# layer2: how the two bias vectors reach the output PSUM banks, with the loads, semaphores and set-up that go with them

A Trainium2 kernel in raw Bass, reviewed for correctness before it was run.

## The reference

~~~python
import numpy as np
import jax
import jax.numpy as jnp
def _softmax(x, axis=-1):
    return jax.nn.softmax(x, axis=axis)
def _gelu(x):
    return jax.nn.gelu(x, approximate=True)
def _silu(x):
    return jax.nn.silu(x)
def _sigmoid(x):
    return jax.nn.sigmoid(x)
def _layernorm(x, axis=-1, eps=1e-05):
    m = jnp.mean(x, axis=axis, keepdims=True)
    v = jnp.var(x, axis=axis, keepdims=True)
    return (x - m) / jnp.sqrt(v + eps)
def _scatter_add(tgt, idx, src, axis=0):
    return tgt.at[idx].add(src)
def _segment_sum(src, seg, n):
    return jax.ops.segment_sum(src, seg, n)
kernel_name = 'mk_gnn_preln_d4_gnn_r32_01146f'
def setup_inputs(seed: int=0):
    np.random.seed(seed)
    _w = jnp.asarray
    def _rec_inputs():
        import jax
        import jax.numpy as jnp
        _gk = jax.random.key(seed)
        x = -8.776e-05 + 1 * jax.random.normal(jax.random.fold_in(_gk, 1), (10000, 512), jnp.float32)
        src = jax.random.randint(jax.random.fold_in(_gk, 2), (10000,), 0, 10000, jnp.int32)
        dst = jnp.minimum((10000 * jax.random.uniform(jax.random.fold_in(_gk, 3), (10000,)) ** 2.0).astype(jnp.int32), 9999)
        _o = jnp.argsort(dst, stable=True)
        src = src[_o]
        dst = dst[_o]
        return (x, src, dst)
    x, src, dst = _rec_inputs()
    def _L0_gnn_setup():
        import jax, jax.numpy as jnp
        import numpy as np
        N_NODES = 10000
        def gnn_layer(x, W, b, src, dst):
            h = x @ W.T + b
            msgs = h[src]
            agg = jax.ops.segment_sum(msgs, dst, num_segments=N_NODES)
            return jax.nn.relu(agg)
        key = jax.random.key(seed)
        ks = jax.random.split(key, 6)
        d_in, d_hid, d_out = (512, 512, 512)
        E = 5000
        x = jax.random.normal(ks[0], (N_NODES, d_in), dtype=jnp.float32)
        edge_index = jax.random.randint(ks[1], (2, E), 0, N_NODES, dtype=jnp.int64)
        s_in = 1.0 / np.sqrt(d_in)
        s_hid = 1.0 / np.sqrt(d_hid)
        W1 = jax.random.uniform(ks[2], (d_hid, d_in), jnp.float32, -s_in, s_in)
        b1 = jax.random.uniform(ks[3], (d_hid,), jnp.float32, -s_in, s_in)
        W2 = jax.random.uniform(ks[4], (d_out, d_hid), jnp.float32, -s_hid, s_hid)
        b2 = jax.random.uniform(ks[5], (d_out,), jnp.float32, -s_hid, s_hid)
        return {'x': x, 'edge_index': edge_index, 'W1': W1, 'b1': b1, 'W2': W2, 'b2': b2}
    _L0_gnn_all = _L0_gnn_setup()
    _L0_gnn_in = {k: v for k, v in _L0_gnn_all.items() if k in ('W1', 'b1', 'W2', 'b2')}
    del _L0_gnn_all
    def _L1_gnn_setup():
        import jax, jax.numpy as jnp
        import numpy as np
        N, D, E = (50000, 512, 12500)
        LN_EPS = 1e-05
        key = jax.random.key(seed)
        ks = jax.random.split(key, 8)
        x = jax.random.normal(ks[0], (N, D), dtype=jnp.float32)
        edge_index = jax.random.randint(ks[1], (2, E), 0, N, dtype=jnp.int64)
        s = 1.0 / np.sqrt(D)
        W1 = jax.random.uniform(ks[2], (D, D), jnp.float32, -s, s)
        b1 = jax.random.uniform(ks[3], (D,), jnp.float32, -s, s)
        W2 = jax.random.uniform(ks[4], (D, D), jnp.float32, -s, s)
        b2 = jax.random.uniform(ks[5], (D,), jnp.float32, -s, s)
        eps = jnp.zeros((), dtype=jnp.float32)
        gamma = jnp.ones((D,), dtype=jnp.float32)
        beta = jnp.zeros((D,), dtype=jnp.float32)
        return {'x': x, 'edge_index': edge_index, 'eps': eps, 'W1': W1, 'b1': b1, 'W2': W2, 'b2': b2, 'gamma': gamma, 'beta': beta}
    _L1_gnn_all = _L1_gnn_setup()
    _L1_gnn_in = {k: v for k, v in _L1_gnn_all.items() if k in ('eps', 'W1', 'b1', 'W2', 'b2', 'gamma', 'beta')}
    del _L1_gnn_all
    def _L2_gnn_setup():
        import jax, jax.numpy as jnp
        import numpy as np
        N_NODES = 10000
        N_EDGES = 5000
        DIM = 512
        LN_EPS = 1e-05
        key = jax.random.key(seed)
        ks = jax.random.split(key, 6)
        scale = 1.0 / np.sqrt(DIM)
        h = jax.random.normal(ks[0], (N_NODES, DIM), dtype=jnp.float32)
        edge_index = jax.random.randint(ks[1], (2, N_EDGES), 0, N_NODES, dtype=jnp.int32)
        W_self = jax.random.normal(ks[2], (DIM, DIM), dtype=jnp.float32) * scale
        b_self = jnp.zeros((DIM,), dtype=jnp.float32)
        W_neigh = jax.random.normal(ks[3], (DIM, DIM), dtype=jnp.float32) * scale
        b_neigh = jnp.zeros((DIM,), dtype=jnp.float32)
        ln_gamma = jnp.ones((DIM,), dtype=jnp.float32)
        ln_beta = jnp.zeros((DIM,), dtype=jnp.float32)
        return {'h': h, 'edge_index': edge_index, 'W_self': W_self, 'b_self': b_self, 'W_neigh': W_neigh, 'b_neigh': b_neigh, 'ln_gamma': ln_gamma, 'ln_beta': ln_beta}
    _L2_gnn_all = _L2_gnn_setup()
    _L2_gnn_in = {k: v for k, v in _L2_gnn_all.items() if k in ('W_self', 'b_self', 'W_neigh', 'b_neigh', 'ln_gamma', 'ln_beta')}
    del _L2_gnn_all
    def _L3_gnn_setup():
        import jax, jax.numpy as jnp
        import numpy as np
        N_NODES = 10000
        N_EDGES = 5000
        D_FEAT = 512
        OUT_CH = 512
        key = jax.random.key(seed)
        k1, k2, k3, k4 = jax.random.split(key, 4)
        x = jax.random.normal(k1, (N_NODES, D_FEAT), dtype=jnp.float32)
        edge_index = jax.random.randint(k2, (N_EDGES, 2), 0, N_NODES, dtype=jnp.int64)
        W = jax.random.normal(k3, (OUT_CH, 2 * D_FEAT), dtype=jnp.float32) / np.sqrt(2 * D_FEAT)
        b = jax.random.normal(k4, (OUT_CH,), dtype=jnp.float32) * 0.01
        return {'x': x, 'edge_index': edge_index, 'num_local_nodes': N_NODES, 'W': W, 'b': b}
    _L3_gnn_all = _L3_gnn_setup()
    _L3_gnn_in = {k: v for k, v in _L3_gnn_all.items() if k in ('W', 'b')}
    del _L3_gnn_all
    return {'x': x, 'src': src, 'dst': dst, 'L0_gnn_W1': _L0_gnn_in['W1'], 'L0_gnn_b1': _L0_gnn_in['b1'], 'L0_gnn_W2': _L0_gnn_in['W2'], 'L0_gnn_b2': _L0_gnn_in['b2'], 'L1_gnn_eps': _L1_gnn_in['eps'], 'L1_gnn_W1': _L1_gnn_in['W1'], 'L1_gnn_b1': _L1_gnn_in['b1'], 'L1_gnn_W2': _L1_gnn_in['W2'], 'L1_gnn_b2': _L1_gnn_in['b2'], 'L1_gnn_gamma': _L1_gnn_in['gamma'], 'L1_gnn_beta': _L1_gnn_in['beta'], 'L2_gnn_W_self': _L2_gnn_in['W_self'], 'L2_gnn_b_self': _L2_gnn_in['b_self'], 'L2_gnn_W_neigh': _L2_gnn_in['W_neigh'], 'L2_gnn_b_neigh': _L2_gnn_in['b_neigh'], 'L2_gnn_ln_gamma': _L2_gnn_in['ln_gamma'], 'L2_gnn_ln_beta': _L2_gnn_in['ln_beta'], 'L3_gnn_W': _L3_gnn_in['W'], 'L3_gnn_b': _L3_gnn_in['b']}
def reference(x, src, dst, L0_gnn_W1, L0_gnn_b1, L0_gnn_W2, L0_gnn_b2, L1_gnn_eps, L1_gnn_W1, L1_gnn_b1, L1_gnn_W2, L1_gnn_b2, L1_gnn_gamma, L1_gnn_beta, L2_gnn_W_self, L2_gnn_b_self, L2_gnn_W_neigh, L2_gnn_b_neigh, L2_gnn_ln_gamma, L2_gnn_ln_beta, L3_gnn_W, L3_gnn_b):
    import jax
    import jax.numpy as jnp
    def _L0_gnn_ref(x, edge_index, W1, b1, W2, b2):
        import jax, jax.numpy as jnp
        import numpy as np
        N_NODES = 10000
        def gnn_layer(x, W, b, src, dst):
            h = x @ W.T + b
            msgs = h[src]
            agg = jax.ops.segment_sum(msgs, dst, num_segments=N_NODES)
            return jax.nn.relu(agg)
        src, dst = (edge_index[0], edge_index[1])
        h = gnn_layer(x, W1, b1, src, dst)
        out = gnn_layer(h, W2, b2, src, dst)
        return out
    def _L1_gnn_ref(x, edge_index, eps, W1, b1, W2, b2, gamma, beta):
        import jax, jax.numpy as jnp
        import numpy as np
        N, D, E = (50000, 512, 12500)
        LN_EPS = 1e-05
        i, j = (edge_index[0], edge_index[1])
        agg = jax.ops.segment_sum(x[j], i, num_segments=x.shape[0])
        h = (1.0 + eps) * x + agg
        h = jax.nn.relu(h @ W1.T + b1)
        h = h @ W2.T + b2
        mu = jnp.mean(h, axis=-1, keepdims=True)
        var = jnp.var(h, axis=-1, keepdims=True)
        out = (h - mu) * jax.lax.rsqrt(var + LN_EPS) * gamma + beta
        return out
    def _L2_gnn_ref(h, edge_index, W_self, b_self, W_neigh, b_neigh, ln_gamma, ln_beta):
        import jax, jax.numpy as jnp
        import numpy as np
        N_NODES = 10000
        N_EDGES = 5000
        DIM = 512
        LN_EPS = 1e-05
        n = h.shape[0]
        src = edge_index[0]
        dst = edge_index[1]
        msg = h[dst] @ W_neigh.T + b_neigh
        neigh = jax.ops.segment_sum(msg, src, num_segments=n)
        deg = jax.ops.segment_sum(jnp.ones(src.shape, h.dtype), src, num_segments=n)
        deg = jnp.maximum(deg, 1.0)
        neigh = neigh / deg[:, None]
        out = jax.nn.relu(h @ W_self.T + b_self + neigh)
        x = h + out
        mean = jnp.mean(x, axis=-1, keepdims=True)
        var = jnp.mean(jnp.square(x - mean), axis=-1, keepdims=True)
        return (x - mean) * jax.lax.rsqrt(var + LN_EPS) * ln_gamma + ln_beta
    def _L3_gnn_ref(x, edge_index, num_local_nodes, W, b):
        import jax, jax.numpy as jnp
        import numpy as np
        N_NODES = 10000
        N_EDGES = 5000
        D_FEAT = 512
        OUT_CH = 512
        src = edge_index[:, 0]
        tgt = edge_index[:, 1]
        x_i = x[src]
        x_j = x[tgt]
        x_ij = jnp.concatenate([x_i, x_j], axis=1)
        m_ij = jax.nn.relu(x_ij @ W.T + b)
        out = jax.ops.segment_sum(m_ij, src, num_segments=num_local_nodes)
        return out
    edge_index = jnp.stack([src, dst])
    edge_index_t = jnp.stack([src, dst], axis=1)
    h = jnp.maximum(_layernorm(x, axis=-1), 0.0)
    x = x + _L0_gnn_ref(h, edge_index, L0_gnn_W1, L0_gnn_b1, L0_gnn_W2, L0_gnn_b2)
    h = jnp.maximum(_layernorm(x, axis=-1), 0.0)
    x = x + _L1_gnn_ref(h, edge_index, L1_gnn_eps, L1_gnn_W1, L1_gnn_b1, L1_gnn_W2, L1_gnn_b2, L1_gnn_gamma, L1_gnn_beta)
    h = jnp.maximum(_layernorm(x, axis=-1), 0.0)
    x = x + _L2_gnn_ref(h, edge_index, L2_gnn_W_self, L2_gnn_b_self, L2_gnn_W_neigh, L2_gnn_b_neigh, L2_gnn_ln_gamma, L2_gnn_ln_beta)
    h = jnp.maximum(_layernorm(x, axis=-1), 0.0)
    x = x + _L3_gnn_ref(h, edge_index_t, 10000, L3_gnn_W, L3_gnn_b)
    return x
_drawn_inputs = setup_inputs
def setup_inputs(seed=0):
    import zlib
    import numpy as np
    out = dict(_drawn_inputs(seed))
    spreads = {'L1_gnn_gamma': (1.0, 0.2),
     'L1_gnn_beta': (0.0, 0.1),
     'L2_gnn_b_self': (0.0, 0.1),
     'L2_gnn_b_neigh': (0.0, 0.273),
     'L2_gnn_ln_gamma': (1.0, 0.2),
     'L2_gnn_ln_beta': (0.0, 0.1)}
    factors = {'L0_gnn_b1': 3.186, 'L3_gnn_b': 8.0}
    for name, (base, spread) in spreads.items():
        noise = np.random.default_rng([zlib.crc32(name.encode()), seed]).standard_normal(out[name].shape)
        drawn = base * np.exp(spread * noise) if base else spread * noise
        out[name] = jnp.asarray(drawn.astype(out[name].dtype))
    for name, factor in factors.items():
        out[name] = (out[name] * factor).astype(out[name].dtype)
    return out
~~~

## The kernel before

This version passed the check below.

Parts that the change does not touch are left out, as marked.

~~~python
from contextlib import ExitStack, contextmanager
import concourse.bass as bass
from concourse import mybir
P = 128
D = 512
C = D // P
EXT = 520
SCALE, BIAS = D, D + 1
SEL = P + 4
SAME, CONT, OPEN, LASTKEY = P, P + 1, P + 2, P + 3
LN_EPS = 1e-5
NOWHERE = 1 << 20
NODES = 10000
F32, F32R, BF16 = mybir.dt.float32, mybir.dt.float32r, mybir.dt.bfloat16
I32, I16 = mybir.dt.int32, mybir.dt.int16
ALU = mybir.AluOpType
ACT = mybir.ActivationFunctionType
AX = mybir.AxisListType
class Tile:
    def __init__(self, k, j, unroll):
        self.k, self.j, self.unroll = k, j, unroll
        self.t = k * unroll + j if j else k * unroll
# ... lines 23 to 47 left out
class Env:
# ... lines 49 to 51 left out
    def sb(self, name, shape, dt):
        return self.ctx.enter_context(self.nc.sbuf_tensor(self.prefix + name, shape, dt))
    def ring(self, name, n, shape, dt):
        return [self.sb(f"{name}{i}", shape, dt) for i in range(n)]
    def ps(self, name, shape, dt=F32):
        return self.ctx.enter_context(self.nc.psum_tensor(self.prefix + name, shape, dt))
    def sem(self, name):
        self.semaphores.append(self.nc.alloc_semaphore(self.prefix + name))
# ... lines 60 to 69 left out
def prepare_orders(nc, io, g):
    NT, N = g.NT, g.N
    KEYS = ("D", "S")
    g.same, g.cont = g.keylast, g.keyprev
    g.ownerc, g.unused, g.ownerdram = g.lastc, g.minus_prev, g.lastdram
    g.sorted = {k: nc.dram_tensor("edges" + k, [N + 3 * P, 4], F32, kind="Internal").ap() for k in KEYS}
    g.xs = [nc.dram_tensor(f"rows{n}", [N + 1, EXT], F32, kind="Internal").ap() for n in range(1, 4)]
# ... lines 77 to 81 left out
    with ExitStack() as ctx:
# ... lines 83 to 120 left out
        q_zero = nc.alloc_semaphore("q_zero")
        with ExitStack() as c1:
            pcount = {k: c1.enter_context(nc.psum_tensor("p_pcount" + k, [P, 512], F32)) for k in KEYS}
            ptr = c1.enter_context(nc.psum_tensor("p_ptr", [P, 512], F32))
            pstart = c1.enter_context(nc.psum_tensor("p_pstart", [P, 512], F32))
            HOT = 8
# ... lines 127 to 222 left out
        U, R = 8, 8
        with ExitStack() as c2:
# ... lines 225 to 240 left out
            RX = 10
# ... lines 242 to 245 left out
            GR = NT // U
# ... lines 247 to 741 left out
def layer0(nc, io, g, second):
    NT, N = g.NT, g.N
    U = 4
    GR = NT // U
    QUAD, RING = 8, 16 if second else 4
    LATE = 2
    if not second:
        g.hold2 = ExitStack()
        g.qrow16 = g.hold2.enter_context(nc.sbuf_tensor("qrow16", [NT, N], I16))
    qrow16 = g.qrow16
    with ExitStack() as ctx:
# ... lines 753 to 758 left out
        G = e.ring("G", U, [P, D if second else EXT], F32)
# ... lines 760 to 764 left out
        LAST = ((NT - 8, 4), (NT - 4, 2), (NT - 2, 2))
        ln = Norm(e, "ln", True, QUAD, LAST) if second else None
        W = None if second else Weights(nc, e, g, [(1, io.L0_W2), (2, io.L1_W1), (3, io.L1_W2)])
# ... lines 768 to 866 left out
        def _(act):
# ... lines 868 to 907 left out
            def preset(T):
# ... lines 909 to 912 left out
                nc.scalar.activation(psum_o[s][:, :], brow[:, :], ACT.Identity,
                                     scale=g.degcol[:, bass.ds(T.t, 1)]).then_inc(s_preset, 1)
            def relu(T):
                s, r = T.slot(2), T.slot(U)
                act.wait_ge(s_biased, T.t + 1)
                wait(act, s_put[r], 16 * T.use(U))
                nc.scalar.activation(rows[:, r, :], psum_o[s][:, :], ACT.Relu).then_inc(s_rows, 1)
            def body(i):
                for u in range(U):
# ... lines 922 to 931 left out
            if second:
                act.wait_ge(s_const, 4)
                straight(GR, 1, 1, body)
            else:
                straight(GR, 1, 1, body, between=lambda i: W.high_part(act, i))
        @block.vector
        def _(dve):
# ... lines 939 to 947 left out
            def add_bias(T):
                s = T.slot(2)
                dve.wait_ge(s_prod, T.t + 1)
                dve.scalar_tensor_tensor(psum_o[s][:, :], brow[:, :], g.degcol[:, bass.ds(T.t, 1)], psum_o[s][:, :],
                                         ALU.mult, ALU.add).then_inc(s_biased, 1)
            def add_x(T):
                s, x, r = T.slot(2), T.slot(U), T.slot(RING)
                dve.wait_ge(s_prod, T.t + 1)
                dve.wait_ge(s_x[x], 16 * (T.use(U) + 1))
                wait(dve, s_put[r], 16 * T.use(RING))
                dve.scalar_tensor_tensor(rows[:, r, 0:D], psum_o[s][:, :], 0.0, xr[x][:, :],
                                         ALU.max, ALU.add).then_inc(s_rows, 1)
            def norm_rows(T):
                dve.wait_ge(s_rows, T.t + 1)
                ln.statistics(dve, T, rows[:, T.slot(RING), 0:D])
            def finish_rows(T):
# ... lines 964 to 1012 left out
            def pick_node(T):
# ... lines 1014 to 1017 left out
                dve.scalar_tensor_tensor(picked[:, :], psum_l[s][:, 0:P], 1.0, hotq[s][:, :], ALU.mult, ALU.mult,
                                         accum_out=found[:, bass.ds(T.t, 1)]).then_inc(e_pick, 1)
            def body(i):
                for u in range(RING):
# ... lines 1022 to 1032 left out
                    if second:
                        at(i, u, -1, RING, NT, finish_rows)
                        at(i, u, -1, RING, NT, pick_node)
            dve.wait_ge(s_const, 4 if second else 3)
            if second:
                straight(NT // RING, 1, 1, body)
# ... lines 1039 to 1062 left out
        def _(pe):
            def sum_edges(T):
                s = T.slot(2)
                pe.wait_ge(s_sel, T.t + 1)
                if second:
                    pe.wait_ge(s_G[T.slot(U)], 16 * (T.use(U) + 1))
                else:
                    pe.wait_ge(s_Gn, T.t + 1)
                wait(pe, s_Tlo, T.t - 1)
                for c in range(C):
                    ins = pe.matmul(psum_t[s][:, c, :], G[T.slot(U)][:, c * P:(c + 1) * P], sel[s][:, :],
                                    start=True, stop=True)
                ins.then_inc(s_summed, 1)
            def multiply(T):
                s = T.slot(2)
                pe.wait_ge(s_Tlo, T.t + 1)
                if second:
                    pe.wait_ge(s_preset, T.t + 1)
                else:
                    wait(pe, s_rows, T.t - 1)
                product(pe, psum_o[s][:, :], Thi[s], Tlo[s], g.Whi[slot], g.Wlo[slot], not second, True, second)\
                    .then_inc(s_prod, 1)
            def put(T):
                s = T.slot(2)
                pe.wait_ge(e_made, T.t + 1)
                pe.matmul(psum_list[0:NT, 0:P], hot_hi[s][:, :], hot_lo[s][:, :],
                          start=isinstance(T.t, int) and T.t == 0,
                          stop=isinstance(T.t, int) and T.t == NT - 1).then_inc(e_put, 1)
            def flag_nodes(name, rows, m):
                if m:
                    pe.wait_ge(n_step, marks["colz"])
                pe.transpose(pflag[:, 0:NT], rows[:, :], g.ident[0:NT, 0:NT]).then_inc(n_pe, 1)
            def count_up(name):
                pe.wait_ge(n_step, marks["totals" + name])
                pe.matmul(psum_r[0:NT, 0:P], colform[:, :], g.before_f[:, :], start=True, stop=False)
                pe.matmul(psum_r[0:NT, 0:P], g.before_f[0:NT, 0:NT], totals[:, :], start=False, stop=True).then_inc(n_pe, 1)
            def turn_places(name):
                pe.wait_ge(n_step, marks["place" + name])
# ... lines 1101 to 1108 left out
            def look(T):
                s = T.slot(2)
                pe.wait_ge(e_hot, T.t + 1)
                wait(pe, e_pick, T.t - 1)
                pe.matmul(psum_l[s][:, 0:P], hotT[s][:, :], g.listed[:, :], start=True, stop=True).then_inc(e_look, 1)
            def body(i):
                for u in range(U):
# ... lines 1116 to 1128 left out
def layer1(nc, io, g):
    NT, N = g.NT, g.N
    U = 4
    GR = NT // U
    PAIRS = NT // 2
    RX = 8
    with ExitStack() as ctx:
        e = Env(nc, ctx, "c_")
        src, out = g.xs[0], g.xs[1]
        W = Weights(nc, e, g, [(0, io.L2_Wn), (1, io.L2_Ws)])
# ... lines 1139 to 1143 left out
        G, X = e.ring("G", U, [P, EXT], F32), e.ring("X", U, [P, EXT], F32)
        H = e.ring("H", 2, [P, D], F32)
        XB = e.sb("XB", [P, RX, D], F32)
# ... lines 1147 to 1167 left out
        def _(sp):
            sp.dma_start(eps1[:, :], io.eps.partition_broadcast(P)).then_inc(s_eps, 16)
            sp.dma_start(gamma[:, :], io.L1_gamma.partition_broadcast(P)).then_inc(s_load, 16)
            sp.dma_start(beta[:, :], io.L1_beta.partition_broadcast(P)).then_inc(s_load, 16)
            sp.dma_start(b1col[:, :], io.L1_b1col).then_inc(s_load, 16)
            sp.dma_start(b2[:, :], io.L1_b2.partition_broadcast(P)).then_inc(s_load, 16)
            sp.wait_ge(s_summed, 1)
            W.load(sp)
            sp.wait_ge(s_eps, 16)
            sp.wait_ge(s_load, 64)
        @block.gpsimd
        def _(pool):
            def start_fetch(T):
                s = T.slot(U)
                wait(pool, s_summed, T.t - 3)
                fetch(pool, G[s][:, :], src, index(g, "S", T, 0)).then_inc(s_G[s], 16)
                wait(pool, s_own, T.t - 3)
                wait(pool, s_XB, T.t - 3)
                fetch(pool, X[s][:, :], src, index(g, "S", T, 2)).then_inc(s_X[s], 16)
            def keep_x(T):
                s = T.slot(U)
                pool.wait_ge(s_X[s], 16 * (T.use(U) + 1))
                if T.t == 0:
                    pool.wait_ge(s_load, 64)
                wait(pool, s_rows, T.t - RX + 1)
                pool.tensor_tensor(XB[:, T.t % RX, :], X[s][:, 0:D], beta[:, :], ALU.add).then_inc(s_XB, 1)
            def lengths_y(T):
                s = T.slot(U)
                if T.t == 0:
                    pool.wait_ge(s_const, 3 + U)
                wait(pool, s_rows, T.t - 2)
                ln_y.make_scales(pool, T, neg_half, ylen[:, s:s + 2])
            def scales_x(T):
# ... lines 1201 to 1218 left out
            for s in range(U):
                pool.wait_ge(s_put[s], 16 * GR)
        @block.scalar
        def _(act):
            def norm_in(T):
                s = T.slot(U)
                act.wait_ge(s_G[s], 16 * (T.use(U) + 1))
                nc.scalar.activation(G[s][:, 0:D], G[s][:, 0:D], ACT.Relu, bias=G[s][:, BIAS:BIAS + 1],
                                     scale=G[s][:, SCALE:SCALE + 1]).then_inc(s_Gn, 1)
                act.wait_ge(s_X[s], 16 * (T.use(U) + 1))
                wait(act, s_summed, T.t - 1)
                nc.scalar.activation(H[T.slot(2)][:, :], X[s][:, 0:D], ACT.Relu, bias=X[s][:, BIAS:BIAS + 1],
                                     scale=X[s][:, SCALE:SCALE + 1]).then_inc(s_own, 1)
            def weigh(T):
                h = H[T.slot(2)][:, :]
                if isinstance(T.t, int) and T.t == 0:
                    act.wait_ge(s_prep, 1)
                act.wait_ge(s_own, T.t + 1)
                nc.scalar.activation(h, h, ACT.Identity, scale=eps1[:, 0:1]).then_inc(s_H, 1)
            def high_sum(T):
                s = T.slot(2)
                act.wait_ge(s_carried, T.t + 1)
                wait(act, s_u, T.use(2))
                nc.scalar.copy(Zhi[:, :, s * P:(s + 1) * P], psum_t[s][:, :, :])\
                    .then_inc(s_Zhi, 1)
            def relu(T):
                if isinstance(T.t, int) and T.t == 0:
                    act.wait_ge(s_load, 64)
                act.wait_ge(s_u, T.t + 1)
                for c in range(C):
                    ins = nc.scalar.activation(psum_u[:, c, :], psum_u[:, c, :], ACT.Relu, bias=b1col[:, c:c + 1])
                ins.then_inc(s_relu, 1)
                act.wait_ge(s_relu, T.t + 1)
                wait(act, s_prod, 2 * (T.t - 1))
                nc.scalar.copy(Uhi[T.slot(2)][:, :, :], psum_u[:, :, :]).then_inc(s_Uhi, 1)
            def body(i):
                for pair in (0, 2):
# ... lines 1256 to 1263 left out
        def _(dve):
# ... lines 1265 to 1275 left out
            def select(T):
                selection(dve, g, "S", T, sel, s_sel, s_summed)
                if isinstance(T.t, int) and T.t == 1:
                    dve.wait_ge(s_eps, 16)
                    dve.tensor_scalar(eps1[:, :], eps1[:, :], 1.0, None, ALU.add).then_inc(s_prep, 1)
                    dve.wait_ge(s_load, 64)
            def norm_y(T):
                o = psum_o[T.slot(4)][:, :]
                dve.wait_ge(s_prod, T.t + 1)
                dve.tensor_tensor(o, o, b2[:, :], ALU.add).then_inc(s_biased, 1)
                dve.wait_ge(s_biased, T.t + 1)
# ... lines 1287 to 1293 left out
            def new_rows(T):
                s = T.slot(4)
                dve.wait_ge(s_cent, T.t + 1)
                dve.wait_ge(ln_y.s_scale, T.use(2) + 1)
                dve.wait_ge(s_XB, T.t + 1)
                wait(dve, s_put[T.slot(U)], 16 * T.use(U))
                dve.scalar_tensor_tensor(rows[:, s, 0:D], psum_o[s][:, :], ylen[:, s:s + 1],
                                         XB[:, bass.ds(T.t % RX, 1), :], ALU.mult, ALU.add).then_inc(s_rows, 1)
            def norm_rows(T):
                dve.wait_ge(s_rows, T.t + 1)
                ln_x.statistics(dve, T, rows[:, T.slot(U), 0:D])
            def finish_rows(T):
                ln_x.finish(dve, tick, T)
            def body(i):
                for pair in (0, 2):
# ... lines 1309 to 1316 left out
                    for u in (pair, pair + 1):
                        at(i, u, 6, U, NT, select)
            dve.memset(neg_half[:, :], -0.5).then_inc(s_const, 1)
            for s in range(2):
                dve.memset(carry[s][:, :], 0.0).then_inc(s_const, 1)
            for s in range(U):
                dve.memset(rows[:, s, BIAS + 1:EXT], 0.0).then_inc(s_const, 1)
            dve.wait_ge(s_const, 3 + U)
            pipeline(dve, GR, 2, 1, body)
        @block.tensor
        def _(pe):
            def sum_edges(T):
# ... lines 1329 to 1333 left out
                for c in range(C):
                    cols = slice(c * P, (c + 1) * P)
                    pe.transpose(psum_t[s][:, c, :], H[s][:, cols], g.ident[:, :])
                    ins = pe.matmul(psum_t[s][:, c, :], G[T.slot(U)][:, cols], sel[s][:, :], start=False, stop=True,
                                    skip_group_check=True)
                ins.then_inc(s_summed, 1)
            def first(T):
                pe.wait_ge(s_Zlo, 2 * T.t + 2)
# ... lines 1342 to 1350 left out
            def second(T):
                s, pair = T.slot(2), T.j // 2
                pe.wait_ge(s_Ulo, T.use(2) + 1)
                wait(pe, s_rows, T.t - 3)
                half = slice(s * P, (s + 1) * P)
                product(pe, psum_o[T.slot(4)][:, :], Uhi[pair][:, :, half], Ulo[pair][:, :, half], g.Whi[3], g.Wlo[3],
                        True, True).then_inc(s_prod, 1)
            def body(i):
                for pair in (0, 2):
                    at(i, pair // 2, 1, 2, PAIRS, first)
                    for u in (pair, pair + 1):
                        at(i, u, 4, U, NT, sum_edges)
                    for u in (pair, pair + 1):
                        at(i, u, 0, U, NT, second)
            pipeline(pe, GR, 2, 0, body)
def layer2(nc, io, g):
    NT, N = g.NT, g.N
    U = 8
    R = 4
    GR = NT // U
    with ExitStack() as ctx:
        e = Env(nc, ctx, "d_")
        src, out = g.xs[1], g.xs[2]
        W = Weights(nc, e, g, [(2, io.L3_W[0:D, :]), (3, io.L3_W[D:2 * D, :])])
        gamma, beta = e.sb("gamma", [P, D], F32), e.sb("beta", [P, D], F32)
        neg_half = e.sb("neghalf", [P, 2], F32)
        bf, br, bias = e.sb("bf", [4, D], F32), e.sb("br", [4, D], F32R), e.sb("bias", [P, D], F32R)
        has = e.ring("has", 2, [P, P], F32R)
        ones_f = e.sb("onesf", [4, P], F32)
        G, X = e.ring("G", R, [P, EXT], F32), e.ring("X", U, [P, EXT], F32)
        H = e.ring("H", U, [P, D], F32)
        sel = e.ring("sel", 2, [P, P], F32)
        carry = e.ring("carry", R, [P, C], F32)
        Thi, Tlo = e.ring("Thi", 2, [P, C, P], F32R), e.ring("Tlo", 2, [P, C, P], F32R)
        Hhi, Hlo = e.ring("Hhi", 2, [P, C, P], F32R), e.ring("Hlo", 2, [P, C, P], F32R)
        rows = e.sb("rows", [P, R, EXT], F32)
        ylen = e.sb("ylen", [P, R], F32)
        ln_y, ln_x = Norm(e, "lny", False), Norm(e, "lnx", True)
        psum_t = [e.ps(f"pt{i}", [P, C, P]) for i in range(2)]
        psum_h = [e.ps(f"ph{i}", [P, C, P]) for i in range(2)]
        psum_o = [e.ps(f"po{i}", [P, D]) for i in range(4)]
        s_load, s_const, s_hi, s_prep, s_zero = (e.sem(n) for n in ("s_load", "s_const", "s_hi", "s_prep", "s_zero"))
        s_ones, s_has = e.sem("s_ones"), e.sems("s_has", 2)
        s_G, s_X, s_put = e.sems("s_G", R), e.sems("s_X", U), e.sems("s_put", R)
        s_Gn, s_H, s_XB = (e.sem(n) for n in ("s_Gn", "s_H", "s_XB"))
        s_sel = e.sem("s_sel")
        s_summed, s_carried, s_copied = e.sem("s_summed"), e.sem("s_carried"), e.sem("s_copied")
        s_turned = e.sem("s_turned")
        s_Thi, s_Tlo, s_Hhi, s_Hlo = (e.sem(n) for n in ("s_Thi", "s_Tlo", "s_Hhi", "s_Hlo"))
        s_prod, s_y, s_cent, s_rows = (e.sem(n) for n in ("s_prod", "s_y", "s_cent", "s_rows"))
        tick = e.sem("tick")
        block = ctx.enter_context(e.block())
        @block.sync
        def _(sp):
            sp.dma_start(gamma[:, :], io.L2_gamma.partition_broadcast(P)).then_inc(s_load, 16)
            sp.dma_start(beta[:, :], io.L2_beta.partition_broadcast(P)).then_inc(s_load, 16)
            sp.dma_start(bf[0:2, :], io.L2_bs.partition_broadcast(2)).then_inc(s_load, 16)
            sp.dma_start(bf[2:4, :], io.L2_bn.partition_broadcast(2)).then_inc(s_load, 16)
            sp.wait_ge(s_load, 64)
            sp.wait_ge(s_ones, 1)
            def load_has(T):
                s = T.slot(2)
                wait(sp, s_prod, T.t - 1)
                sp.sem_inc(tick, 1)
                sp.dma_start(has[s][2:4, :].bitcast(F32), g.ownerdram[:, bass.ds(T.t, 1), :]).then_inc(s_has[s], 16)
            def body(i):
                for u in range(U):
                    at(i, u, 1, U, NT, load_has)
            pipeline(sp, GR, 1, 0, body, between=lambda n: W.load_one(sp, n))
        @block.gpsimd
        def _(pool):
            def start_fetch(T):
                s = T.slot(R)
                x = T.slot(U)
                if T.t < 2:
                    fetch(pool, X[x][:, :], src, index(g, "S", T, 2)).then_inc(s_X[x], 16)
                wait(pool, s_summed, T.t - 3)
                fetch(pool, G[s][:, :], src, index(g, "S", T, 0)).then_inc(s_G[s], 16)
                if T.t >= 2:
                    wait(pool, s_rows, T.t - 7)
                    fetch(pool, X[x][:, :], src, index(g, "S", T, 2)).then_inc(s_X[x], 16)
            def keep_x(T):
                x = X[T.slot(U)][:, 0:D]
                pool.wait_ge(s_H, T.t + 1)
                if T.t == 0:
                    pool.wait_ge(s_load, 64)
                pool.tensor_tensor(x, x, beta[:, :], ALU.add).then_inc(s_XB, 1)
            def lengths_y(T):
                s = T.slot(R)
                if T.t == 0:
                    pool.wait_ge(s_const, 2 + 2 * R)
                wait(pool, s_rows, T.t - 2)
                ln_y.make_scales(pool, T, neg_half, ylen[:, s:s + 2])
            def scales_x(T):
                s = T.slot(R)
                ln_x.make_scales(pool, T, neg_half, rows[:, s:s + 2, SCALE])
                ln_x.make_biases(pool, T, rows[:, s:s + 2, SCALE], rows[:, s:s + 2, BIAS])
            def store(T):
                s = T.slot(R)
                pool.wait_ge(ln_x.s_bias, T.t // 2 + 1)
                put_rows(pool, out, index(g, "S", T, 2), rows[:, s, :], N - 1).then_inc(s_put[s], 16)
            def body(i):
                for pair in (0, 2, 4, 6):
                    at(i, pair, -2, U, NT, lengths_y)
                    for u in (pair, pair + 1):
                        at(i, u, 5, U, NT, start_fetch)
                    for u in (pair, pair + 1):
                        at(i, u, 2, U, NT, keep_x)
                    at(i, pair, -2, U, NT, scales_x)
                    for u in (pair, pair + 1):
                        at(i, u, -2, U, NT, store)
            straight(GR, 1, 1, body, between=lambda n: n < 2 and W.split_low(pool, n))
# ... lines 1463 to 1465 left out
        def _(act):
            def norm_in(T):
                s, x = T.slot(R), T.slot(U)
                act.wait_ge(s_X[x], 16 * (T.use(U) + 1))
                wait(act, s_y, T.t - 7)
                nc.scalar.activation(H[x][:, :], X[x][:, 0:D], ACT.Relu, bias=X[x][:, BIAS:BIAS + 1],
                                     scale=X[x][:, SCALE:SCALE + 1]).then_inc(s_H, 1)
                act.wait_ge(s_G[s], 16 * (T.use(R) + 1))
                nc.scalar.activation(G[s][:, 0:D], G[s][:, 0:D], ACT.Relu, bias=G[s][:, BIAS:BIAS + 1],
                                     scale=G[s][:, SCALE:SCALE + 1]).then_inc(s_Gn, 1)
            def high_own(T):
                s = T.slot(2)
                act.wait_ge(s_turned, T.t + 1)
                wait(act, s_prod, T.t - 1)
                nc.scalar.copy(Hhi[s][:, :, :], psum_h[s][:, :, :]).then_inc(s_Hhi, 1)
            def high_sum(T):
                s = T.slot(2)
                act.wait_ge(s_carried, T.t + 1)
                nc.scalar.copy(Thi[s][:, :, :], psum_t[s][:, :, :]).then_inc(s_Thi, 1)
            def body(i):
                for u in range(U):
                    at(i, u, 1, U, NT, high_own)
                    at(i, u, 1, U, NT, high_sum)
                    at(i, u, 3, U, NT, norm_in)
            act.wait_ge(s_load, 64)
            nc.scalar.copy(br[:, :], bf[:, :]).then_inc(s_hi, 1)
            act.wait_ge(s_const, 1)
            act.wait_ge(s_zero, 3)
            nc.scalar.copy(has[0][0:4, :], ones_f[:, :])
            nc.scalar.copy(has[1][0:4, :], ones_f[:, :]).then_inc(s_ones, 1)
            pipeline(act, GR, 1, 0, body, between=lambda n: W.split_high(act, n))
        @block.vector
        def _(dve):
            def carried(T):
                carry_in(dve, g, "S", T, psum_t, carry, s_summed, s_copied, s_carried)
            def low_own(T):
                s = T.slot(2)
                dve.wait_ge(s_Hhi, T.t + 1)
                dve.tensor_tensor(Hlo[s][:, :, :], psum_h[s][:, :, :], Hhi[s][:, :, :].bitcast(F32),
                                  ALU.subtract).then_inc(s_Hlo, 1)
            def low_sum(T):
                s = T.slot(2)
                dve.wait_ge(s_Thi, T.t + 1)
                dve.tensor_tensor(Tlo[s][:, :, :], psum_t[s][:, :, :], Thi[s][:, :, :].bitcast(F32),
                                  ALU.subtract).then_inc(s_Tlo, 1)
            def select(T):
                s, one = T.slot(2), bass.ds(T.t, 1)
                wait(dve, s_summed, T.t - 1)
                dve.tensor_scalar(sel[s][:, :], g.selrows["S"][:, one, 0:P], g.keycol["S"][:, one], g.rdeg[:, one],
                                  ALU.is_equal, ALU.mult).then_inc(s_sel, 1)
            def add_own(T):
                s = T.slot(R)
                dve.wait_ge(s_prod, T.t + 1)
                dve.scalar_tensor_tensor(psum_o[s][:, :], psum_o[s][:, :], 0.0, H[T.slot(U)][:, :],
                                         ALU.max, ALU.add).then_inc(s_y, 1)
                dve.wait_ge(s_y, T.t + 1)
                ln_y.statistics(dve, T, psum_o[s][:, :])
            def finish_y(T):
                ln_y.finish(dve, tick, T)
            def center(T):
                s = T.slot(R)
                dve.wait_ge(ln_y.s_mean, T.t + 1)
                dve.scalar_tensor_tensor(psum_o[s][:, :], psum_o[s][:, :], ln_y.mean(T), gamma[:, :],
                                         ALU.subtract, ALU.mult).then_inc(s_cent, 1)
            def new_rows(T):
                s = T.slot(R)
                dve.wait_ge(s_cent, T.t + 1)
                dve.wait_ge(ln_y.s_scale, T.use(2) + 1)
                dve.wait_ge(s_XB, T.t + 1)
                wait(dve, s_put[s], 16 * T.use(R))
                dve.scalar_tensor_tensor(rows[:, s, 0:D], psum_o[s][:, :], ylen[:, s:s + 1], X[T.slot(U)][:, 0:D],
                                         ALU.mult, ALU.add).then_inc(s_rows, 1)
            def norm_rows(T):
                dve.wait_ge(s_rows, T.t + 1)
                ln_x.statistics(dve, T, rows[:, T.slot(R), 0:D])
            def finish_rows(T):
                ln_x.finish(dve, tick, T)
            def body(i):
                for u in range(U):
                    at(i, u, -1, U, NT, add_own)
                    at(i, u, -1, U, NT, finish_y)
                    at(i, u, 1, U, NT, carried)
                    at(i, u, 1, U, NT, low_own)
                    at(i, u, 1, U, NT, low_sum)
                    if u % 2 == 0:
                        at(i, u, -2, U, NT, center)
                        at(i, u, -1, U, NT, center)
                        at(i, u, 3, U, NT, select)
                        at(i, u, -2, U, NT, new_rows)
                    else:
                        at(i, u, -2, U, NT, new_rows)
                        for n in (-3, -2):
                            at(i, u, n, U, NT, norm_rows)
                            at(i, u, n, U, NT, finish_rows)
                        at(i, u, 3, U, NT, select)
            for t in (*has, bias):
                dve.memset(t[:, :].bitcast(F32), 0.0).then_inc(s_zero, 1)
            dve.memset(ones_f[:, :], 1.0).then_inc(s_const, 1)
            dve.memset(neg_half[:, :], -0.5).then_inc(s_const, 1)
            for s in range(R):
                dve.memset(carry[s][:, :], 0.0).then_inc(s_const, 1)
                dve.memset(rows[:, s, BIAS + 1:EXT], 0.0).then_inc(s_const, 1)
            dve.wait_ge(s_load, 64)
            dve.wait_ge(s_const, 2 + 2 * R)
            dve.wait_ge(s_hi, 1)
            dve.wait_ge(s_zero, 3)
            stack_bias(dve, g, bf, br[:, :].bitcast(F32), bias, s_prep, 0)
            pipeline(dve, GR, 1, 1, body)
        @block.tensor
        def _(pe):
            def sum_edges(T):
                s, r = T.slot(2), T.slot(R)
                pe.wait_ge(s_H, T.t + 1)
                wait(pe, s_Hlo, T.t - 1)
                for c in range(C):
                    ins = pe.transpose(psum_h[s][:, c, :], H[T.slot(U)][:, c * P:(c + 1) * P], g.ident[:, :])
                ins.then_inc(s_turned, 1)
                pe.wait_ge(s_sel, T.t + 1)
                pe.wait_ge(s_Gn, T.t + 1)
                wait(pe, s_Tlo, T.t - 1)
                for c in range(C):
                    cols = slice(c * P, (c + 1) * P)
                    ins = pe.matmul(psum_t[s][:, c, :], G[r][:, cols], sel[s][:, :], start=True, stop=True)
                ins.then_inc(s_summed, 1)
            def multiply(T):
                s, o = T.slot(2), psum_o[T.slot(R)][:, :]
                if isinstance(T.t, int) and T.t == 0:
                    pe.wait_ge(s_prep, 3)
                pe.wait_ge(s_has[s], 16 * (T.use(2) + 1))
                wait(pe, s_rows, T.t - 3)
                pe.matmul(o, has[s][:, :], bias[:, :], start=True, stop=False)
                pe.wait_ge(s_Hlo, T.t + 1)
                product(pe, o, Hhi[s], Hlo[s], g.Whi[1], g.Wlo[1], False, False)
                pe.wait_ge(s_Tlo, T.t + 1)
                product(pe, o, Thi[s], Tlo[s], g.Whi[0], g.Wlo[0], False, True).then_inc(s_prod, 1)
            def body(i):
                for u in range(U):
                    at(i, u, 1, U, NT, sum_edges)
                    at(i, u, 0, U, NT, multiply)
            pipeline(pe, GR, 1, 0, body)
def layer3(nc, io, g):
    NT, N = g.NT, g.N
    U = 4
    GR = NT // U
    ENDS = ("src", "dst")
    INDEX = {"src": 1, "dst": 0}
    with ExitStack() as ctx:
        e = Env(nc, ctx, "f_")
        src = g.xs[2]
        b3 = e.sb("b3", [P, D], F32)
        G = {k: e.ring("G" + k, U, [P, EXT], F32) for k in ENDS}
        X = e.ring("X", U, [P, EXT], F32)
        Hhi = {k: e.ring("Hhi" + k, 2, [P, C, P], F32R) for k in ENDS}
        Hlo = {k: e.ring("Hlo" + k, 2, [P, C, P], F32R) for k in ENDS}
        sel = e.ring("sel", 2, [P, P], F32R)
        Mhi, Mlo = e.ring("Mhi", 2, [P, D], F32R), e.ring("Mlo", 2, [P, D], F32R)
# ... lines 1622 to 1637 left out
        def _(sp):
            sp.dma_start(b3[:, :], io.L3_b.partition_broadcast(P)).then_inc(s_load, 16)
            sp.wait_ge(s_load, 16)
            def move_tail(T):
                s = T.slot(2)
# ... lines 1643 to 1654 left out
        def _(pool):
# ... lines 1656 to 1660 left out
            def fetch_x(T):
                s = T.slot(U)
                wait(pool, s_rows, T.t - 3)
                fetch(pool, X[s][:, :], src, index(g, "S", T, 2)).then_inc(s_X[s], 16)
            def store(T):
                s = T.slot(U)
                pool.wait_ge(s_rows, T.t + 1)
                put_rows(pool, io.out, index(g, "S", T, 2), rows[s][:, :], N - 1).then_inc(s_put[s], 16)
            def body(i):
# ... lines 1670 to 1674 left out
            for s in range(U):
                pool.wait_ge(s_put[s], 16 * GR)
        @block.scalar
        def _(act):
            def norm_in(T):
                s = T.slot(U)
                for k in ENDS:
                    act.wait_ge(s_G[k][s], 16 * (T.use(U) + 1))
                    nc.scalar.activation(G[k][s][:, 0:D], G[k][s][:, 0:D], ACT.Relu, bias=G[k][s][:, BIAS:BIAS + 1],
                                         scale=G[k][s][:, SCALE:SCALE + 1]).then_inc(s_Gn[k], 1)
            def high(T):
                s = T.slot(2)
                for k in ENDS:
                    act.wait_ge(s_turned[k], T.t + 1)
                    wait(act, s_msg, T.t - 1)
                    nc.scalar.copy(Hhi[k][s][:, :, :], psum_h[k][:, :, :]).then_inc(s_Hhi[k], 1)
            def message(T):
                s = T.slot(2)
# ... lines 1693 to 1695 left out
            def keep_tail(T):
                s = T.slot(2)
                act.wait_ge(s_sum, T.t + 1)
                wait(act, s_tail0[s], 16 * T.use(2))
                act.sem_inc(tick, 1)
                nc.scalar.copy(tail[s][P - 32:P, :], psum_o[s][P - 32:P, :]).then_inc(s_tail, 1)
            def body(i):
                for u in range(U):
# ... lines 1704 to 1709 left out
        def _(dve):
# ... lines 1711 to 1727 left out
            def carry_on(T):
                s, before, one = T.slot(2), (T.j - 1) % 2, bass.ds(T.t, 1)
                dve.wait_ge(s_tail0[s], 16 * (T.use(2) + 1))
                wait(dve, s_added, T.t)
                dve.scalar_tensor_tensor(carry[s][:, :], carry[before][:, :], g.same["S"][0:1, one], tail0[s][:, :],
                                         ALU.mult, ALU.add).then_inc(s_carry, 1)
            def combine(T):
# ... lines 1735 to 1737 left out
                dve.scalar_tensor_tensor(psum_o[s][0:1, :], carry[before][:, :], g.cont["S"][0:1, one],
                                         psum_o[s][0:1, :], ALU.mult, ALU.add).then_inc(s_added, 1)
                dve.wait_ge(s_added, T.t + 1)
                dve.wait_ge(s_X[T.slot(U)], 16 * (T.use(U) + 1))
                wait(dve, s_put[T.slot(U)], 16 * T.use(U))
                dve.tensor_tensor(rows[T.slot(U)][:, :], psum_o[s][:, :], X[T.slot(U)][:, 0:D], ALU.add).then_inc(s_rows, 1)
            def body(i):
                for u in range(U):
# ... lines 1746 to 1751 left out
            for s in range(2):
                dve.memset(carry[s][:, :], 0.0).then_inc(s_const, 1)
            dve.wait_ge(s_load, 16)
            dve.wait_ge(s_const, 2)
            pipeline(dve, GR, 1, 1, body)
        @block.tensor
        def _(pe):
# ... lines 1759 to 1772 left out
            def sum_edges(T):
                s = T.slot(2)
                pe.wait_ge(s_sel, T.t + 1)
                pe.wait_ge(s_Mlo, T.t + 1)
                wait(pe, s_rows, T.t - 1)
                pe.matmul(psum_o[s][:, :], sel[s][:, :], Mhi[s][:, :], start=True, stop=False)
                pe.matmul(psum_o[s][:, :], sel[s][:, :], Mlo[s][:, :], start=False, stop=True).then_inc(s_sum, 1)
            def body(i):
                for u in range(U):
# ... lines 1782 to 1785 left out
WEIGHTS = {"L0_W1": "L0_gnn_W1", "L0_W2": "L0_gnn_W2", "L1_W1": "L1_gnn_W1", "L1_W2": "L1_gnn_W2",
           "L2_Ws": "L2_gnn_W_self", "L2_Wn": "L2_gnn_W_neigh", "L3_W": "L3_gnn_W"}
VECTORS = {"L0_b1": "L0_gnn_b1", "L0_b2": "L0_gnn_b2", "L1_b1": "L1_gnn_b1", "L1_b2": "L1_gnn_b2",
# ... lines 1789 to 1793 left out
def program(nc, io, N):
    NT = N // P
    g = Named()
    g.NT, g.N = NT, N
    def dram(name, shape, dt=F32):
        return nc.dram_tensor(name, shape, dt, kind="Internal").ap()
# ... lines 1800 to 1830 left out
def kernel(**inputs):
# ... lines 1832 to 1836 left out
    N = -(-nodes // (8 * P)) * 8 * P
# ... lines 1838 to 1850 left out
    for name, a in arrays.items():
        io.__dict__[name] = nc.dram_tensor("in_" + name, a.shape, mybir.dt.from_np(a.dtype), kind="ExternalInput").ap()
    io.out = nc.dram_tensor("out_x", (N, D), F32, kind="ExternalOutput").ap()
# ... lines 1854 to 1857 left out
~~~

## The change

The third layer adds `b_self` to every row and `b_neigh` to rows whose node owns edges. Until now a small matmul of a `has` matrix against a stacked high/low bias opened each accumulation group, which needed a DMA per tile and a chain of set-up steps. The new version has the Vector engine write `bias_sum * ownerc + bias_own` in fp32 straight into `psum_o`, and both products then accumulate onto it with no start flag. The sync engine's per-tile loop goes away, so it loads the next weights in one go, as `layer1` does.

~~~diff
--- before.py
+++ after.py
@@ -1373,11 +1373,9 @@
         src, out = g.xs[1], g.xs[2]
         W = Weights(nc, e, g, [(2, io.L3_W[0:D, :]), (3, io.L3_W[D:2 * D, :])])
         gamma, beta = e.sb("gamma", [P, D], F32), e.sb("beta", [P, D], F32)
         neg_half = e.sb("neghalf", [P, 2], F32)
-        bf, br, bias = e.sb("bf", [4, D], F32), e.sb("br", [4, D], F32R), e.sb("bias", [P, D], F32R)
-        has = e.ring("has", 2, [P, P], F32R)
-        ones_f = e.sb("onesf", [4, P], F32)
+        bias_own, bias_sum = e.sb("biasown", [P, D], F32), e.sb("biassum", [P, D], F32)
         G, X = e.ring("G", R, [P, EXT], F32), e.ring("X", U, [P, EXT], F32)
         H = e.ring("H", U, [P, D], F32)
         sel = e.ring("sel", 2, [P, P], F32)
         carry = e.ring("carry", R, [P, C], F32)
@@ -1388,10 +1386,9 @@
         ln_y, ln_x = Norm(e, "lny", False), Norm(e, "lnx", True)
         psum_t = [e.ps(f"pt{i}", [P, C, P]) for i in range(2)]
         psum_h = [e.ps(f"ph{i}", [P, C, P]) for i in range(2)]
         psum_o = [e.ps(f"po{i}", [P, D]) for i in range(4)]
-        s_load, s_const, s_hi, s_prep, s_zero = (e.sem(n) for n in ("s_load", "s_const", "s_hi", "s_prep", "s_zero"))
-        s_ones, s_has = e.sem("s_ones"), e.sems("s_has", 2)
+        s_load, s_const, s_preset = (e.sem(n) for n in ("s_load", "s_const", "s_preset"))
         s_G, s_X, s_put = e.sems("s_G", R), e.sems("s_X", U), e.sems("s_put", R)
         s_Gn, s_H, s_XB = (e.sem(n) for n in ("s_Gn", "s_H", "s_XB"))
         s_sel = e.sem("s_sel")
         s_summed, s_carried, s_copied = e.sem("s_summed"), e.sem("s_carried"), e.sem("s_copied")
@@ -1403,21 +1400,13 @@
         @block.sync
         def _(sp):
             sp.dma_start(gamma[:, :], io.L2_gamma.partition_broadcast(P)).then_inc(s_load, 16)
             sp.dma_start(beta[:, :], io.L2_beta.partition_broadcast(P)).then_inc(s_load, 16)
-            sp.dma_start(bf[0:2, :], io.L2_bs.partition_broadcast(2)).then_inc(s_load, 16)
-            sp.dma_start(bf[2:4, :], io.L2_bn.partition_broadcast(2)).then_inc(s_load, 16)
+            sp.dma_start(bias_own[:, :], io.L2_bs.partition_broadcast(P)).then_inc(s_load, 16)
+            sp.dma_start(bias_sum[:, :], io.L2_bn.partition_broadcast(P)).then_inc(s_load, 16)
             sp.wait_ge(s_load, 64)
-            sp.wait_ge(s_ones, 1)
-            def load_has(T):
-                s = T.slot(2)
-                wait(sp, s_prod, T.t - 1)
-                sp.sem_inc(tick, 1)
-                sp.dma_start(has[s][2:4, :].bitcast(F32), g.ownerdram[:, bass.ds(T.t, 1), :]).then_inc(s_has[s], 16)
-            def body(i):
-                for u in range(U):
-                    at(i, u, 1, U, NT, load_has)
-            pipeline(sp, GR, 1, 0, body, between=lambda n: W.load_one(sp, n))
+            sp.wait_ge(s_summed, 1)
+            W.load(sp)
         @block.gpsimd
         def _(pool):
             def start_fetch(T):
                 s = T.slot(R)
@@ -1437,9 +1426,9 @@
                 pool.tensor_tensor(x, x, beta[:, :], ALU.add).then_inc(s_XB, 1)
             def lengths_y(T):
                 s = T.slot(R)
                 if T.t == 0:
-                    pool.wait_ge(s_const, 2 + 2 * R)
+                    pool.wait_ge(s_const, 1 + 2 * R)
                 wait(pool, s_rows, T.t - 2)
                 ln_y.make_scales(pool, T, neg_half, ylen[:, s:s + 2])
             def scales_x(T):
                 s = T.slot(R)
@@ -1486,14 +1475,8 @@
                 for u in range(U):
                     at(i, u, 1, U, NT, high_own)
                     at(i, u, 1, U, NT, high_sum)
                     at(i, u, 3, U, NT, norm_in)
-            act.wait_ge(s_load, 64)
-            nc.scalar.copy(br[:, :], bf[:, :]).then_inc(s_hi, 1)
-            act.wait_ge(s_const, 1)
-            act.wait_ge(s_zero, 3)
-            nc.scalar.copy(has[0][0:4, :], ones_f[:, :])
-            nc.scalar.copy(has[1][0:4, :], ones_f[:, :]).then_inc(s_ones, 1)
             pipeline(act, GR, 1, 0, body, between=lambda n: W.split_high(act, n))
         @block.vector
         def _(dve):
             def carried(T):
@@ -1512,8 +1495,13 @@
                 s, one = T.slot(2), bass.ds(T.t, 1)
                 wait(dve, s_summed, T.t - 1)
                 dve.tensor_scalar(sel[s][:, :], g.selrows["S"][:, one, 0:P], g.keycol["S"][:, one], g.rdeg[:, one],
                                   ALU.is_equal, ALU.mult).then_inc(s_sel, 1)
+            def preset(T):
+                s = T.slot(R)
+                wait(dve, s_rows, T.t - 3)
+                dve.scalar_tensor_tensor(psum_o[s][:, :], bias_sum[:, :], g.ownerc[:, bass.ds(T.t, 1)], bias_own[:, :],
+                                         ALU.mult, ALU.add).then_inc(s_preset, 1)
             def add_own(T):
                 s = T.slot(R)
                 dve.wait_ge(s_prod, T.t + 1)
                 dve.scalar_tensor_tensor(psum_o[s][:, :], psum_o[s][:, :], 0.0, H[T.slot(U)][:, :],
@@ -1543,8 +1531,9 @@
             def body(i):
                 for u in range(U):
                     at(i, u, -1, U, NT, add_own)
                     at(i, u, -1, U, NT, finish_y)
+                    at(i, u, 1, U, NT, preset)
                     at(i, u, 1, U, NT, carried)
                     at(i, u, 1, U, NT, low_own)
                     at(i, u, 1, U, NT, low_sum)
                     if u % 2 == 0:
@@ -1557,20 +1546,14 @@
                         for n in (-3, -2):
                             at(i, u, n, U, NT, norm_rows)
                             at(i, u, n, U, NT, finish_rows)
                         at(i, u, 3, U, NT, select)
-            for t in (*has, bias):
-                dve.memset(t[:, :].bitcast(F32), 0.0).then_inc(s_zero, 1)
-            dve.memset(ones_f[:, :], 1.0).then_inc(s_const, 1)
             dve.memset(neg_half[:, :], -0.5).then_inc(s_const, 1)
             for s in range(R):
                 dve.memset(carry[s][:, :], 0.0).then_inc(s_const, 1)
                 dve.memset(rows[:, s, BIAS + 1:EXT], 0.0).then_inc(s_const, 1)
             dve.wait_ge(s_load, 64)
-            dve.wait_ge(s_const, 2 + 2 * R)
-            dve.wait_ge(s_hi, 1)
-            dve.wait_ge(s_zero, 3)
-            stack_bias(dve, g, bf, br[:, :].bitcast(F32), bias, s_prep, 0)
+            dve.wait_ge(s_const, 1 + 2 * R)
             pipeline(dve, GR, 1, 1, body)
         @block.tensor
         def _(pe):
             def sum_edges(T):
@@ -1588,17 +1571,13 @@
                     ins = pe.matmul(psum_t[s][:, c, :], G[r][:, cols], sel[s][:, :], start=True, stop=True)
                 ins.then_inc(s_summed, 1)
             def multiply(T):
                 s, o = T.slot(2), psum_o[T.slot(R)][:, :]
-                if isinstance(T.t, int) and T.t == 0:
-                    pe.wait_ge(s_prep, 3)
-                pe.wait_ge(s_has[s], 16 * (T.use(2) + 1))
-                wait(pe, s_rows, T.t - 3)
-                pe.matmul(o, has[s][:, :], bias[:, :], start=True, stop=False)
+                pe.wait_ge(s_preset, T.t + 1)
                 pe.wait_ge(s_Hlo, T.t + 1)
-                product(pe, o, Hhi[s], Hlo[s], g.Whi[1], g.Wlo[1], False, False)
+                product(pe, o, Hhi[s], Hlo[s], g.Whi[1], g.Wlo[1], False, False, True)
                 pe.wait_ge(s_Tlo, T.t + 1)
-                product(pe, o, Thi[s], Tlo[s], g.Whi[0], g.Wlo[0], False, True).then_inc(s_prod, 1)
+                product(pe, o, Thi[s], Tlo[s], g.Whi[0], g.Wlo[0], False, True, True).then_inc(s_prod, 1)
             def body(i):
                 for u in range(U):
                     at(i, u, 1, U, NT, sum_edges)
                     at(i, u, 0, U, NT, multiply)
~~~

## The check

The check is the build for the chip, then a run in the instruction-level simulator with its race detector on. The run must end, and the outputs must be finite and agree with the reference within bounds. The ways it can end:

A. it passes
B. a data race: two accesses to the same memory (SBUF, PSUM or DRAM) that nothing orders, a PSUM bank conflict among them
C. a semaphore race: a wait that different increments can meet, or an increment or clear that is not ordered with a wait and can change what the wait sees
D. deadlock or hang: instructions wait on each other for ever, whether the build finds the cycle, the simulator stops, or the run times out
E. NaN or inf turns up in an output or on the way
F. wrong values: finite, but they differ from the reference by more than the check allows
G. a read of memory that was never written or still holds another tile's data, or an access out of bounds
H. the build refuses the kernel: no space, an operand or instruction that the hardware rules do not allow, or a check of the builder such as low-precision accumulation
I. the chip stops the program with an error

## The review, before the run

**Written-bits under the preset (least trust).** Every matmul on `psum_o` in `layer2` now has start False. The Trainium skill's page "PSUM — Partial Sum Buffer" says Vector writes do not touch the written-bits, and that a matmul without the start flag adds only where the bit is set. The first use of each of the four banks therefore depends on what `layer1` left.

- `layer2` allocates `psum_t` (2 banks), `psum_h` (2), then `psum_o` (4), so `psum_o` sits in the last four of eight.
- `layer1` ends each of its own four `psum_o` banks with `product(..., True, True)` over [128, 512], which leaves every bit set.
- If `layer1` allocates `psum_t`, `psum_u` (4 x 256 fp32, 2 banks), `psum_o` in that order, the banks coincide. Those declarations are not shown.
- If `psum_u` or `psum_t` lay under a later `po`, repeated starts would leave some columns clear. Tiles 0 to 3 would then lose bias there.
- Once inside `layer2`, nothing clears these banks. `psum_t` and `psum_h` fill whole banks of their own.
- The second pass of `layer0` already seeds `psum_o` from an engine and multiplies with start False, and it passed. Bits therefore survive a change of scope.

**psum_o reuse.** `preset(T)` does `wait(dve, s_rows, T.t - 3)`, so `new_rows(T-4)`, the last reader of that slot, is finished. At DVE step t, `preset(t+1)` needs `s_rows >= t-2`, and `new_rows(t-3)` ran at step t-1. The engine's wait on itself is met by earlier program order. `add_own`, the statistics and `center` of T-4 all precede `new_rows(T-4)`.

**PE against DVE.** `pe.wait_ge(s_preset, T.t + 1)` matches one increment per tile. It carries the dropped `s_rows` wait transitively. `add_own` still waits on `s_prod`, so no two engines share a bank at once.

**Deadlock.** `preset(T)` stands before `low_own(T)` and `low_sum(T)` in the DVE body. PE already waited for those two in `multiply(T)`, so no new cycle appears. Offset 1 fits the single lead trip of `pipeline(dve, GR, 1, 1, body)`.

**SP.** `sp.wait_ge(s_summed, 1)` needs `sum_edges(0)`, which needs `norm_in(0)` and `select(0)` but no weight load. ACT's lead trip contains `high_sum(0)`, which needs `s_carried >= 1` and hence `s_summed >= 1`. A `split_high` placed after that trip cannot block the load. `layer1` uses the same two SP lines. `tick` is no longer incremented by SP, and no wait on it is visible.

**Counts.** `s_const` is now 1 + 2 x 4 = 9, and both waits say `1 + 2 * R`. `s_load` is four DMAs, 64. DVE waits for 64 before the pipeline, so `bias_own` and `bias_sum` have landed. ACT's removed waits guarded only `bf`, `br`, `has` and `ones_f`. No removed name remains in the shown code.

**Owner column.** `g.ownerc[:, bass.ds(T.t, 1)]` replaces `g.ownerdram[:, T, :]`. Both are bound side by side as `lastc` and `lastdram`, so a [P, NT] fp32 column with the same flags is the natural reading. Its lifetime and final contents are in code not shown. This is the second doubt.

**Operands and space.** All three inputs are SBUF fp32 from partition 0, and the output is fp32 in PSUM. SBUF use falls from about 7.5 KiB to 4 KiB per partition. Five fewer semaphores are allocated overall.

**Product call.** The ninth positional argument matches the seeded `layer0` call. The first product has stop False and the second has stop True.

**Numerics.** The bias is now exact fp32 and no longer a high/low split. Owner 0 or 1 gives `b_self` or `b_self + b_neigh`, which equals the mean plus bias for nodes with edges.

Chances: A 0.82, B 0.03, C 0.01, D 0.03, E 0.01, F 0.07, G 0.01, H 0.02, I 0.00.

Forecast: A.

## The result

The version passed the check. It also gave the right result on a Trainium2 chip.

## Why

The riskiest place is the accumulation onto a bank that the Vector engine has filled. `preset` writes `psum_o[s]`, and the opening matmul with `start=True` is gone, while both calls of `product` in `multiply` pass False for the start flag as before. The page "PSUM — Partial Sum Buffer" of the Trainium skill says that a Vector write leaves the written-bits as they are, and that a matmul without the start flag adds where the bit is set and overwrites where it is clear. So the seed survives only if the bits of all 512 columns are already set at the first use of each of the four banks.

No instruction shown in `layer2` sets them beforehand. The state comes from an earlier matmul. `layer1` ends its four full-width `psum_o` tiles with `product(..., True, True)`. If those tiles lie in the same banks, every column is set. The tile shapes, which for `layer1` are inferred from how the tiles are used, support this: two `psum_t`, a `psum_u` of two banks and four `psum_o` fill eight banks, as two `psum_t`, two `psum_h` and four `psum_o` do in `layer2`. After the first use no start flag touches these banks, so the bits stay set.

A clear bit would have cost the first tile in that bank its bias in those columns, with no error raised. The test inputs give `L2_gnn_b_self` a spread of 0.1 and `L2_gnn_b_neigh` one of 0.273, so such a loss would not have been hidden by zero biases. The pass and the right result on the chip fit set bits. The declarations in `layer1` are left out, so the bank order itself is not proved.

The second place is reuse of the four `psum_o` slots. `wait(dve, s_rows, T.t - 3)` means that `new_rows(T-4)`, the last reader of the slot, has finished. At DVE step t the preset is for tile t+1 and needs `s_rows` at t-2. Step t-1 held `new_rows(t-3)`, which brings the count to exactly t-2, so the wait is met by earlier work of the same engine. A threshold one higher would need `new_rows(t-2)`, which comes later in the same step, and the Vector engine would wait for itself (not run). With a threshold one lower, the preset's own wait would no longer hold it until the slot's last reader has completed (not run).

Between engines, `pe.wait_ge(s_preset, T.t + 1)` orders the matmuls after the seed, and `dve.wait_ge(s_prod, T.t + 1)` in `add_own` orders the readers after the matmuls. The old `wait(pe, s_rows, T.t - 3)` could go because the preset now carries it. In code order, `preset(T)` stands before `low_own(T)` and `low_sum(T)`, for which `multiply(T)` waited already. The new wait therefore adds no cycle.

The third place is the owner flag. `g.ownerc` is bound to `g.lastc` beside `g.ownerdram` and `g.lastdram`. Stale or differently ordered flags would have added `b_neigh` to the wrong rows. The passing values speak for a right column, though its making is left out.

The counts close. Four DMAs give `s_load` 64, and the Vector engine waits for that before its first preset. `s_const` receives 1 + 2 × 4 = 9, as both waits say. Leaving the old 2 + 2 * R in the Vector engine's wait would have stopped it at 9 of 10 (not run).

On SP, `sp.wait_ge(s_summed, 1)` needs only the first `sum_edges`, which uses no new weights. The bodies of `W.load` and `W.split_high` are left out, and the run shows that they fit together.

## On a chip

The written-bits outlive a kernel and a wrong bit gives wrong numbers without an error, by the same PSUM page. Here the version also gave the right result on a Trainium2 chip. No chip run shown covers repeated runs or other kernels run before it, but `layer1`'s matmuls set the bits anew in each run if the banks coincide.

## The review in hindsight

The forecast was right. The step that decided it was the chain from "`layer1` ends each of its own four `psum_o` banks with `product(..., True, True)`" to "Once inside `layer2`, nothing clears these banks". It was backed by the seeded product in `layer0`, which had already passed in the version before.

The slot arithmetic for `preset(t+1)` closed the self-wait, and the count of nine for `s_const` closed the set-up. The review said openly that the bank order and the owner column lie in code left out, and the pass agrees with both readings without proving the first.

One argument could have been added. The drawn biases are not zero, so a bias lost through clear bits or wrong flags had a real chance of showing in the comparison.

## What to carry to other kernels

When an engine write replaces the opening matmul of an accumulation group, find which earlier matmul of the same kernel last set the written-bits of every column in every quadrant of that bank, and check that no later start flag and no later transpose of 1- or 2-byte elements, from any tile that lies in the bank, clears part of it. Then move the slot's reuse wait to the new first writer, and compare its threshold with where the releasing instruction stands in that engine's own program order. When set-up steps are removed, recount every semaphore they fed and every wait on it.
